# A change to a kernel

A Trainium2 kernel in raw Bass. Each change is traced through the code before it is run; then its result is given, and at the end why.

## The inputs

From the reference program:

~~~python
kernel_name = 'mk_adj_ffn_d1_adj_r2_4d13cf'
~~~

The reference program's inputs, by name, type and shape:

~~~text
x: float32 [16, 512, 128]
adj: float32 [512, 512]
L0_gnn_alpha_train: float32 [512]
L0_gnn_w: float32 [128, 128]
L0_gnn_d: float32 [128]
L0_gnn_fc_in_w: float32 [128, 128]
L0_gnn_fc_in_b: float32 [128]
L0_ffn_router_w: float32 [8, 128]
L0_ffn_w1: float32 [8, 341, 128]
L0_ffn_w2: float32 [8, 128, 341]
L0_ffn_w3: float32 [8, 341, 128]
~~~

## The kernel

This version passes the check below. Parts that the changes do not touch are left out, as marked.

~~~python
from contextlib import ExitStack
from math import comb
import numpy as np
import concourse.bass as bass
from concourse import mybir
F32 = mybir.dt.float32
F16 = mybir.dt.float16
U32 = mybir.dt.uint32
I32 = mybir.dt.int32
ALU = mybir.AluOpType
ACT = mybir.ActivationFunctionType
AX = mybir.AxisListType.X
P = 128
D = 128
N = 512
NC = N // P
NB = 16
TOKENS = NB * N
STEPS = 8
DT = 1.0 / STEPS
EPS = 1e-5
GB = 4
NG = NB // GB
GT = GB * NC
E = 8
HID = 341
HC = 3
SLOT = 256
CAP = TOKENS + SLOT
DUMMY = E * CAP
ROWS = DUMMY + SLOT
NTILES = (2 * TOKENS + E * (SLOT - 1)) // SLOT
NTAB = 80
UNROLL = 8
FIRST = 16
ROW = D + 1 + E
SA = [0, 10, 14, 12]
SV = [0, 6, 10]
SZ = 6
SW = 6
SU = 6
def p2(n):
    return float(2.0 ** n)
C_ID, C_IOM, C_EB, C_TOK, C_SCAN, C_BIN, C_TILE, C_ONE, C_END = np.cumsum(
# ... lines 45 to 60 left out
    pad = np.zeros((SLOT, ROW), np.uint32)
    pad[:, D] = TOKENS + np.arange(SLOT)
    return c, h, pad
def wait_apart(eng, sem, value, tiny):
    eng.wait_ge(sem, value)
    tiny()
class Steps:
    def __init__(self, eng, sem, index, per):
        self.eng, self.sem, self.base, self.per, self.n = eng, sem, index * per, per, 0
    def done(self, ins):
        self.n += 1
        return ins.then_inc(self.sem, 1)
    def wait(self):
        self.eng.wait_ge(self.sem, self.base + self.n)
    def wait_apart(self, tiny):
        wait_apart(self.eng, self.sem, self.base + self.n, tiny)
    def end(self):
        assert self.n == self.per, (self.n, self.per)
def gnn_moe_kernel(nc, x, adj, adj_t, alpha, w_t, d, fc_w, fc_b, router_t, w1_t, w3_t, w2_t, c32, c16, pad, out):
    with ExitStack() as ctx:
        def sb(name, shape, dt):
            return ctx.enter_context(nc.sbuf_tensor(name, shape, dt))
        def sem(name):
            return ctx.enter_context(nc.semaphore(name))
        slots = nc.dram_tensor("slots", (ROWS, ROW), U32, kind="Internal").ap()
        k32 = sb("k32", [P, C_END], F32)
        k16 = sb("k16", [P, 3 * P], F16)
        ident16, tri16, ones16 = k16[:, 0:P], k16[:, P:2 * P], k16[:, 2 * P:3 * P]
        ident32 = k32[:, C_ID:C_ID + P]
        X = sb("X", [P, (NB + 1) * NC, D], F32)
        stage = sb("stage", [P, 4096], F32)
        adjT = stage[:, 0:2048].rearrange("p (k n) -> p k n", k=NC)
        adjN = stage[:, 2048:4096].rearrange("p (k n) -> p k n", k=NC)
        B = sb("B", [P, 3, 2, NC, N], F16)
# ... lines 95 to 102 left out
        xn = sb("xn", [P, 2, NC, D], F32)
        Xh = sb("Xh", [P, 2, 2, NC, D], F16)
        XT = sb("XT", [P, 2, 2, N], F16)
        V = sb("V", [P, 2, 2, 2, N], F16)
# ... lines 107 to 109 left out
        Uf = sb("Uf", [P, 2, GB * D], F32)
        U = sb("U", [P, 2, NC, GB * D], F16)
# ... lines 112 to 125 left out
        XR = sb("XR", [P, 2, 2, NC, P], F16)
# ... lines 127 to 148 left out
        slotf = sb("slotf", [P, 2, GT], F32)
        idx = sb("idx", [P, 2, GT], U32)
        run = sb("run", [P, E], F32)
        tok = sb("tok", [P, GT], F32)
        cnt = sb("cnt", [P, 4, E], F32)
        cnti = sb("cnti", [P, 2, E], I32)
        padrow = sb("padrow", [P, E], I32)
# ... lines 156 to 162 left out
        ut = xn2[0:9].rearrange("p a k d -> p (a k d)")[:, 0:N]
        ind = stage[:, 0:3 * NTAB * E].rearrange("p (a t e) -> p a t e", a=3, t=NTAB)
        tabf = stage[:, 3 * NTAB * E:3 * NTAB * E + 6 * NTAB].rearrange("p (a t) -> p a t", a=6)
        tabi = stage[:, 3 * NTAB * E + 6 * NTAB:3 * NTAB * E + 12 * NTAB].bitcast(I32).rearrange("p (a t) -> p a t", a=6)
        Bw = B[:].rearrange("p a b k n -> p (a b k n)")
        at = [0]
        def carve(words16, dt, pattern, **k):
            a = Bw[:, at[0]:at[0] + words16]
            at[0] += words16
            if dt != F16:
                a = a.bitcast(dt)
            return a.rearrange(pattern, **k)
        XS = carve(UNROLL * 2 * 2 * ROW, U32, "p (r a w) -> p r a w", r=UNROLL, a=2)
        XSh, XSf = XS.bitcast(F16), XS.bitcast(F32)
        XTf = carve(2 * 2 * SLOT, F16, "p (r h s) -> p r h s", r=2, h=2)
        sil = carve(2 * 2 * HC * SLOT, F32, "p (r c s) -> p r c s", r=2, c=HC)
        hf = xn2[:].rearrange("p a k d -> p (a k d)")[:, 0:HC * SLOT].rearrange("p (c s) -> p c s", c=HC)
        Hh = carve(2 * 2 * HC * SLOT, F16, "p (r h c s) -> p r h c s", r=2, h=2, c=HC)
        Y = xn[:, :, 0:2, :]
        assert at[0] <= 3 * 2 * NC * N
        ps = ctx.enter_context(nc.psum_tensor("ps", [P, 8, 512], F32))
        psT = ps[:, 0, :].bitcast(F16).rearrange("p (h n) -> p h n", h=2)
        psR = ps[:, 7, :]
        S = {}
        def s(name):
            if name not in S:
                S[name] = sem(name)
            return S[name]
        x_rows = x.rearrange("b (k p) d -> p (b k) d", p=P)
        out_rows = out[0:TOKENS, :].rearrange("(t p) d -> p t d", p=P)
        def y_free(t, u):
            return FIRST + (32 * (t // 2) if isinstance(t, int) else 16 * t - 16 * (u % 2))
        def tiles_loop(eng, early, front, back):
            def step(t, u):
                if not isinstance(t, int) or t + 2 < NTILES:
                    early(t + 2, (u + 2) % UNROLL)
                if not isinstance(t, int) or t + 1 < NTILES:
                    front(t + 1, (u + 1) % UNROLL)
                back(t, u)
            early(0, 0)
            early(1, 1)
            front(0, 0)
            whole = (NTILES - 2) // UNROLL
            for u in range(UNROLL):
                step(u, u)
            with eng.Fori(1, whole) as i:
                for u in range(UNROLL):
                    step(i * UNROLL + u, u)
            for t in range(whole * UNROLL, NTILES):
                step(t, t % UNROLL)
        block = ctx.enter_context(nc.Block())
        @block.sync
        def _(sp):
# ... lines 216 to 231 left out
            sp.wait_ge(s("a_split"), 2)
            sp.dma_start(stage[:, 0:E * HID], w1_t).then_inc(s("in_f"), 16)
            sp.wait_ge(s("f_split"), 1)
            sp.dma_start(stage[:, 0:E * HID], w3_t).then_inc(s("in_f"), 16)
            sp.wait_ge(s("f_split"), 2)
            for c in range(HC):
                n = min(P, HID - c * P)
                sp.dma_start(stage[0:n, c * E * D:(c + 1) * E * D], w2_t[c * P:c * P + n, :]).then_inc(s("in_f"), 16)
            with sp.Fori(0, NG) as g:
                sp.wait_ge(s("x2_steps"), NC * (g + 1))
                sp.dma_start(out_rows[:, bass.ds(g * GT, GT), :], X[:, bass.ds(g * GT, GT), :]).then_inc(s("out_st"), 16)
            sp.wait_ge(s("out_st"), 16 * NG)
            sp.wait_ge(s("table"), 1)
            for e in range(E):
                r = sp.value_load(padrow[0:1, e:e + 1], min_val=0, max_val=DUMMY - SLOT)
                sp.dma_start(slots[bass.ds(r, SLOT), :], pad).then_inc(s("pad_st"), 16)
            sp.wait_ge(s("pad_st"), 16 * E)
            sp.wait_ge(s("added1"), FIRST)
            for q in range(NC):
                sp.wait_ge(s(f"moved{q}"), 16 * 2 * GB * NG)
            for t in range(UNROLL):
                r = sp.value_load(tabi[0:1, 0, t:t + 1], min_val=0, max_val=DUMMY)
                sp.dma_start(XS[:, t], slots[bass.ds(r, SLOT), :].rearrange("(p a) w -> p a w", a=2)).then_inc(s(f"xs{t}"), 16)
            with sp.Fori(1, NTILES // UNROLL) as i:
                for u in range(UNROLL):
                    sp.wait_ge(s(f"added{u % 2}"), FIRST + 16 * UNROLL * i - 16 * UNROLL + 32 * (u // 2 + 1))
                    r = sp.value_load(tabi[0:1, 0, bass.ds(i * UNROLL + u, 1)], min_val=0, max_val=DUMMY)
                    sp.dma_start(XS[:, u], slots[bass.ds(r, SLOT), :].rearrange("(p a) w -> p a w", a=2)).then_inc(s(f"xs{u}"), 16)
            for t in range(NTILES // UNROLL * UNROLL, NTILES):
                u = t % UNROLL
                sp.wait_ge(s(f"added{u % 2}"), FIRST + 32 * ((t - UNROLL) // 2 + 1))
                r = sp.value_load(tabi[0:1, 0, t:t + 1], min_val=0, max_val=DUMMY)
                sp.dma_start(XS[:, u], slots[bass.ds(r, SLOT), :].rearrange("(p a) w -> p a w", a=2)).then_inc(s(f"xs{u}"), 16)
            sp.wait_ge(s("added0"), FIRST + 32 * ((NTILES + 1) // 2))
            sp.wait_ge(s("added1"), FIRST + 32 * (NTILES // 2))
        @block.gpsimd
        def _(pool):
            tiny = lambda: nc.gpsimd.tensor_tensor(spare[:, 2:3], mhalf[:, 0:1], mhalf[:, 0:1], ALU.add).then_inc(s("tick"), 1)
            nc.gpsimd.memset(mhalf[:], -0.5).then_inc(s("mhalf"), 1)
            nc.gpsimd.memset(Uf[:, 0, :], 0.0).then_inc(s("zero_out"), 1)
            nc.gpsimd.memset(X[:, NB * NC:, :], 0.0).then_inc(s("zero_x"), 1)
            nc.gpsimd.memset(W1[:, :, :, HID:], 0.0)
            nc.gpsimd.memset(W3[:, :, :, HID:], 0.0)
            nc.gpsimd.memset(W2[:, :, :, HC - 1, :], 0.0).then_inc(s("zero_w"), 1)
            nc.gpsimd.memset(uall[:, :, 0:1], p2(SU)).then_inc(s("u0"), 1)
            pool.wait_ge(s("zero_out"), 1)
            nc.gpsimd.dma_start(out[TOKENS:TOKENS + SLOT, :].rearrange("(a p) d -> p a d", p=P),
                                Uf[:, 0, 0:2 * D].rearrange("p (a d) -> p a d", a=2)).then_inc(s("added0"), 16)
            nc.gpsimd.dma_start(slots[DUMMY:DUMMY + SLOT, :], pad).then_inc(s("added1"), 16)
            pool.wait_ge(s("mhalf"), 1)
            def ln1_rstd(b, q):
                pool.wait_ge(s("var"), b + 1)
                nc.gpsimd.tensor_tensor(rstd[:, q], var[:, q], mhalf[:], ALU.pow).then_inc(s("rstd"), 1)
            def ln1_lo(b, q):
                pool.wait_ge(s("xn_hi"), b + 1)
                nc.gpsimd.tensor_tensor(Xh[:, q, 1], xn[:, q], Xh[:, q, 0], ALU.subtract).then_inc(s("xn_split"), 1)
            def route(g):
                wait_apart(pool, s("route"), g + 2, tiny)
            def scatters(tiles):
                for tt in tiles:
                    for k in range(2):
                        nc.gpsimd.indirect_dma_start(
                            out=slots, out_offset=bass.IndirectOffsetOnAxis(ap=idx[:, k, tt:tt + 1], axis=0),
                            in_=pay[:, tt, :], in_offset=None).then_inc(s(f"moved{tt // GB}"), 16)
            def ln2_rstd(g, q):
                pool.wait_ge(s("var2"), NC * g + q + 1)
                nc.gpsimd.tensor_tensor(rstd2[:, q % 2], var2[:, q % 2], mhalf[:], ALU.pow).then_inc(s("rstd2"), 1)
            def bias_add(b):
                pool.wait_ge(s("xn_ready"), b + 1)
                nc.gpsimd.tensor_tensor(X[:, bass.ds(b * NC, NC), :], X[:, bass.ds(b * NC, NC), :], biasf[:],
                                        ALU.add).then_inc(s("x_bias"), 1)
            ln1_rstd(0, 0)
            ln1_lo(0, 0)
            pool.wait_ge(s("bias"), 1)
            def body(g, tail, moves):
                if moves:
                    route(g - 2)
                for j in range(GB):
                    b = g * GB + j
                    bias_add(b)
                    ln1_rstd(b + 1, (j + 1) % 2)
                    if moves and j < 2:
                        scatters(range(8 * j, 8 * j + 2))
                    ln1_lo(b + 1, (j + 1) % 2)
                    if moves and j == 0:
                        scatters(range(2, 8))
                    if moves and j == 1:
                        scatters(range(10, 12))
                    if tail and j == 1:
                        for q in range(NC):
                            ln2_rstd(g - 1, q)
                            if moves and q < 2:
                                scatters(range(12 + 2 * q, 14 + 2 * q))
            body(0, False, False)
            body(1, True, False)
            with pool.Fori(2, NG) as g:
                body(g, True, True)
            route(NG - 2)
            scatters(range(GT))
            for q in range(NC):
                ln2_rstd(NG - 1, q)
            route(NG - 1)
            scatters(range(GT))
            pool.wait_ge(s("table"), 1)
            pool.wait_ge(s("out_st"), 16 * NG)
            def add_tile(t, u, col):
                w0 = pool.value_load(tabi[0:1, 2, col], min_val=FIRST, max_val=32 * NTAB)
                w1 = pool.value_load(tabi[0:1, 3, col], min_val=FIRST, max_val=32 * NTAB)
                pool.wait_ge(s("added0"), w0)
                pool.wait_ge(s("added1"), w1)
                pool.wait_ge(s("tick"), NG + t)
                wait_apart(pool, s("y_ready"), t + 1, tiny)
                for a in range(2):
                    nc.gpsimd.indirect_dma_start(
                        out=out, out_offset=bass.IndirectOffsetOnAxis(ap=XS[:, u, a, D:D + 1], axis=0),
                        in_=Y[:, u % 2, a, :], in_offset=None, compute_op=ALU.add).then_inc(s(f"added{u % 2}"), 16)
            with pool.Fori(0, NTILES // UNROLL) as i:
                for u in range(UNROLL):
                    add_tile(i * UNROLL + u, u, bass.ds(i * UNROLL + u, 1))
# ... lines 351 to 353 left out
        def _(act):
            copy = lambda o, i, sc=1.0: nc.scalar.activation(o, i, ACT.Copy, scale=sc)
            act.wait_ge(s("in_a"), 32)
            nc.scalar.activation(sig, alf, ACT.Sigmoid).then_inc(s("sig"), 1)
            act.wait_ge(s("in_n"), 32)
            nc.scalar.activation(sigc[:], alfc[:], ACT.Sigmoid).then_inc(s("sig"), 1)
            def ln1_hi(b, q):
                act.wait_ge(s("xn_ready"), b + 1)
                copy(Xh[:, q, 0], xn[:, q]).then_inc(s("xn_hi"), 1)
            ln1_hi(0, 0)
            act.wait_ge(s("a_full"), 1)
            copy(B[:, 0, 0], adjT).then_inc(s("a_hi"), 1)
            act.wait_ge(s("a_full"), 2)
            copy(An[:, 0], adjN).then_inc(s("a_hi"), 1)
            for j in (1, 2):
                for i in range(NC):
                    act.wait_ge(s("pow_done"), (j - 1) * NC + i + 1)
                    copy(B[:, j, 0, i], ps[:, 4 + i, :], p2(SA[j + 1] - SA[1] - SA[j])).then_inc(s("pow_hi"), 1)
            def xt_evac(b, q):
                act.wait_ge(s("xt_done"), b + 1)
                copy(XT[:, q], psT).then_inc(s("xt_ready"), 1)
            def v_hi(b, q, r):
                act.wait_ge(s("v_done"), 2 * b + r + 1)
                copy(V[:, q, 0, r], ps[:, 1 + r, :], p2(SV[r + 1] - SA[r + 1])).then_inc(s("v_hi"), 1)
            def z_hi(b, j, cs):
                for c in cs:
                    act.wait_ge(s("z_done"), NC * b + c + 1)
                    z = ps[:, 3 + c % 2, 0:3 * D]
                    copy(Z2[:, 0, c, j, :], z[:, 0:D], p2(-SZ))
                    copy(Z1[:, c, j, :], z[:, D:2 * D], p2(-SZ)).then_inc(s("z_hi"), 1)
            def u_hi(g):
                for i in range(NC):
                    act.wait_ge(s("u_full"), NC * g + i + 1)
                    copy(U[:, 0, i], Uf[:, i % 2]).then_inc(s("u_hi"), 1)
            def ln2_hi(g, q, moved):
                act.wait_ge(s("xn2_ready"), NC * g + q + 1)
                if moved:
                    act.wait_ge(s(f"moved{q}"), 16 * 2 * GB * g)
                copy(payh[:, q * GB:(q + 1) * GB, 0:D], xn2[:, q % 2]).then_inc(s("xn2_hi"), 1)
            def rt_evac(g, q):
                act.wait_ge(s("rt_done"), NC * g + q + 1)
                copy(XR[:, q % 2].rearrange("p h t n -> p (h t n)"), ps[:, 5 + q % 2, :].bitcast(F16)).then_inc(s("rt_ready"), 1)
            def expo(g):
                act.wait_ge(s("dl_ready"), g + 1)
                nc.scalar.activation(ex[:], dl[:], ACT.Exp, scale=p2(-SW)).then_inc(s("ex_ready"), 1)
            def weights(k):
                if k < 2:
                    act.wait_ge(s("in_f"), 16 * (k + 1))
                    src = stage[:, 0:E * HID].rearrange("p (e h) -> p e h", e=E)
                    copy((W1, W3)[k][:, 0, :, 0:HID], src, p2(SW)).then_inc(s("f_hi"), 1)
                else:
                    act.wait_ge(s("in_f"), 16 * (2 + HC))
                    act.wait_ge(s("zero_w"), 1)
                    for c in range(HC):
                        n = min(P, HID - c * P)
                        src = stage[0:n, c * E * D:(c + 1) * E * D].rearrange("p (e d) -> p e d", e=E)
                        ins = copy(W2[0:n, 0, :, c, :], src, p2(SW))
                    ins.then_inc(s("f_hi"), 1)
            def body(g, tail, moved):
                for j in range(GB):
                    b = g * GB + j
                    xt_evac(b, j % 2)
                    if tail and j == 3:
                        rt_evac(g - 1, 2)
                        rt_evac(g - 1, 3)
                    v_hi(b, j % 2, 0)
                    if tail and j == 2:
                        ln2_hi(g - 1, 3, moved)
                    v_hi(b, j % 2, 1)
                    if j < 3:
                        ln1_hi(b + 1, (j + 1) % 2)
                    if tail and j == 0:
                        u_hi(g - 1)
                    if j:
                        z_hi(b - 1, j - 1, (0, 1))
                    if tail and j == 3:
                        expo(g - 1)
                    if j == 3:
                        ln1_hi(b + 1, (j + 1) % 2)
                    if j:
                        z_hi(b - 1, j - 1, (2, 3))
                    if tail and j == 1:
                        for q in range(3):
                            ln2_hi(g - 1, q, moved)
                    if tail and j == 2:
                        rt_evac(g - 1, 0)
                        rt_evac(g - 1, 1)
                    if not tail and j < 3:
                        weights(j)
                z_hi(g * GB + 3, 3, range(NC))
# ... lines 444 to 453 left out
            def xt(t, u):
                q = u % 2
                act.reg_load(expert[u], tabi[0:1, 1, t:t + 1] if isinstance(t, int) else tabi[0:1, 1, bass.ds(t, 1)])
                act.wait_ge(s("fx_done"), t + 1)
                copy(XTf[:, q], ps[:, 6, 0:SLOT].bitcast(F16).rearrange("p (h s) -> p h s", h=2)).then_inc(s("fx_ready"), 1)
            def silu(t, q):
                for c in range(HC):
                    act.wait_ge(s("h_done"), HC * t + c + 1)
                    nc.scalar.activation(sil[:, q, c], ps[:, HC * q + c, 0:SLOT], ACT.Silu,
                                         scale=p2(-SW)).then_inc(s("sil"), 1)
            expert = [act.alloc_register(f"act_expert{u}") for u in range(UNROLL)]
            def y_out(t, u):
                e = act.snap(expert[u], min_val=0, max_val=E - 1)
                act.wait_ge(s("y_done"), t + 1)
                if not (isinstance(t, int) and t < 2):
                    act.wait_ge(s(f"added{u % 2}"), y_free(t, u))
                for a in range(2):
                    ins = nc.scalar.activation(Y[:, u % 2, a], ps[:, 7, a * D:(a + 1) * D], ACT.Identity,
                                               scale=XSf[:, u, a, bass.ds(e + (D + 1), 1)])
                ins.then_inc(s("y_ready"), 1)
            act.wait_ge(s("table"), 1)
            tiles_loop(act, xt, lambda t, u: silu(t, u % 2), y_out)
        @block.vector
        def _(dve):
# ... lines 478 to 481 left out
            def ln_stats(rows, q, name, index, st, m, va, out_sem):
# ... lines 483 to 492 left out
                steps.wait()
                v.tensor_scalar(va_, m_[:, :, 1], EPS, None, ALU.add).then_inc(s(out_sem), 1)
                steps.end()
            def ln1_stats(b, q):
                ln_stats(lambda c: X[:, b * NC + c, :] if isinstance(b, int) else X[:, bass.ds(b * NC + c, 1), :].rearrange("p a d -> p (a d)"),
                         q, "ln1_st", b, stats, mv, var, "var")
            def ln1_norm(b, q):
                dve.wait_ge(s("rstd"), b + 1)
                for c in range(NC):
                    row = X[:, b * NC + c, :] if isinstance(b, int) else X[:, bass.ds(b * NC + c, 1), :].rearrange("p a d -> p (a d)")
                    ins = v.tensor_scalar(xn[:, q, c], row, mv[:, q, c, 0:1], rstd[:, q, c:c + 1], ALU.subtract, ALU.mult)
                ins.then_inc(s("xn_ready"), 1)
# ... lines 505 to 509 left out
            w.wait()
            v.tensor_scalar(wd, wt, dcol[:, 1:2], None, ALU.mult).then_inc(s("wd"), 1)
            dve.wait_ge(s("wp_done"), 1)
            v.scalar_tensor_tensor(Wp[:, 1], ps[:, 7, 0:D], DT, idt, ALU.mult, ALU.add).then_inc(s("wp"), 1)
            dve.wait_ge(s("wp_done"), 2)
            v.tensor_copy(Wp[:, 2], ps[:, 6, 0:D]).then_inc(s("wp"), 1)
# ... lines 516 to 519 left out
            dve.wait_ge(s("wp_done"), 4)
            v.tensor_copy(Wp[:, 5:9], ps[:, 4, 0:4 * D].rearrange("p (a d) -> p a d", a=4)).then_inc(s("wp"), 1)
            ln1_norm(0, 0)
            a = Steps(dve, s("a_steps"), 0, 2)
            dve.wait_ge(s("sig"), 1)
            for k in range(NC):
                blk = adjT[:, k, k * P:(k + 1) * P]
# ... lines 527 to 540 left out
            dve.wait_ge(s("a_hi"), 1)
            v.tensor_tensor(B[:, 0, 1], adjT, B[:, 0, 0], ALU.subtract).then_inc(s("a_split"), 1)
            dve.wait_ge(s("a_hi"), 2)
            v.tensor_tensor(An[:, 1], adjN, An[:, 0], ALU.subtract).then_inc(s("a_split"), 1)
            dve.wait_ge(s("in_c"), 32)
            w.done(v.tensor_scalar(wr16[:, 0], wr32[:], p2(SW), None, ALU.mult))
            w.wait()
            v.scalar_tensor_tensor(wr16[:, 1], wr32[:], p2(SW), wr16[:, 0], ALU.mult, ALU.subtract).then_inc(s("router"), 1)
            dve.wait_ge(s("fw_done"), 3)
            for p in range(9):
# ... lines 551 to 595 left out
            v.tensor_copy(biasf[:], ps[:, 6, :].rearrange("p (k d) -> p k d", k=NC)).then_inc(s("bias"), 1)
            v.tensor_copy(run[:], k32[:, C_EB:C_EB + E]).then_inc(s("route"), 1)
            w.done(v.tensor_copy(tok[:], k32[:, C_TOK:C_TOK + GT]))
            w.wait()
            dve.wait_ge(s("zero_x"), 1)
            dve.wait_ge(s("zero_out"), 1)
            dve.wait_ge(s("added0"), FIRST)
            def v_lo(b, q, r):
                dve.wait_ge(s("v_hi"), 2 * b + r + 1)
                v.scalar_tensor_tensor(V[:, q, 1, r], ps[:, 1 + r, :], p2(SV[r + 1] - SA[r + 1]), V[:, q, 0, r],
                                       ALU.mult, ALU.subtract).then_inc(s("v_split"), 1)
            def z_lo(b, j, cs):
                for c in cs:
                    if c == 0:
                        dve.wait_ge(s("x_bias"), b + 1)
                    dve.wait_ge(s("z_hi"), NC * b + c + 1)
                    z = ps[:, 3 + c % 2, 0:3 * D]
                    if isinstance(b, int):
                        row = X[:, b * NC + c, :]
                    else:
                        row = X[:, bass.ds(b * NC + c, 1), :].rearrange("p a d -> p (a d)")
                    v.scalar_tensor_tensor(row, z[:, 2 * D:3 * D], p2(-SZ), row, ALU.mult, ALU.add)
                    v.scalar_tensor_tensor(Z2[:, 1, c, j, :], z[:, 0:D], p2(-SZ), Z2[:, 0, c, j, :],
                                           ALU.mult, ALU.subtract).then_inc(s("z_split"), 1)
            def u_all(g):
                def lo(i):
                    dve.wait_ge(s("u_hi"), NC * g + i + 1)
                    v.tensor_tensor(U[:, 1, i], Uf[:, i % 2], U[:, 0, i], ALU.subtract).then_inc(s("u_lo"), 1)
                for i in range(NC):
                    dve.wait_ge(s("s2_done"), 2 * NC * g + i + 1)
                    if i >= 2:
                        dve.wait_ge(s("u_lo"), NC * g + i - 1)
                    v.scalar_tensor_tensor(Uf[:, i % 2], ps[:, 5 + i % 2, :], p2(-SA[3]), Z1[:, i].rearrange("p b d -> p (b d)"),
                                           ALU.mult, ALU.add).then_inc(s("u_full"), 1)
                    if i:
                        lo(i - 1)
                lo(NC - 1)
            def x2_chunk(g, q):
                st = Steps(dve, s("x2_steps"), g * NC + q, 1)
                dve.wait_ge(s("s2_done"), 2 * NC * g + NC + q + 1)
                rows = X[:, bass.ds(g * GT, GT), :].rearrange("p (b k) d -> p b k d", k=NC)[:, :, q, :]
                st.done(v.scalar_tensor_tensor(rows, ps[:, 5 + q % 2, :].rearrange("p (b d) -> p b d", b=GB), p2(-SA[3]), rows,
                                               ALU.mult, ALU.add))
                st.wait()
                row = lambda c: rows[:, c, :]
                ln_stats(row, q % 2, "ln2_st", g * NC + q, stats2, mv2, var2, "var2")
            def ln2_norm(g, q):
                rows = X[:, bass.ds(g * GT, GT), :].rearrange("p (b k) d -> p b k d", k=NC)[:, :, q, :]
                dve.wait_ge(s("rstd2"), NC * g + q + 1)
                for c in range(GB):
                    ins = v.tensor_scalar(xn2[:, q % 2, c], rows[:, c, :], mv2[:, q % 2, c, 0:1], rstd2[:, q % 2, c:c + 1],
                                          ALU.subtract, ALU.mult)
                ins.then_inc(s("xn2_ready"), 1)
            def ln2_lo(g, q):
                dve.wait_ge(s("xn2_hi"), NC * g + q + 1)
                v.tensor_tensor(payh[:, q * GB:(q + 1) * GB, D:2 * D], xn2[:, q % 2], payh[:, q * GB:(q + 1) * GB, 0:D],
                                ALU.subtract).then_inc(s("xn2_lo"), 1)
# ... lines 653 to 655 left out
            def first_choice(g):
                st = Steps(dve, s("first"), g, 4)
                dve.wait_ge(s("logits"), g + 1)
                st.done(v.tensor_reduce(mx[:], lg, AX, ALU.max))
                st.wait()
                v.tensor_tensor(dl[:], lg, wide(mx[:]), ALU.subtract).then_inc(s("dl_ready"), 1)
                dve.wait_ge(s("dl_ready"), g + 1)
                st.done(v.scalar_tensor_tensor(key[:], dl[:], 0.0, iom, ALU.is_equal, ALU.mult))
                st.wait()
                st.done(v.tensor_reduce(first[:], key[:], AX, ALU.min))
                st.wait()
                st.done(v.tensor_tensor(oh[:, 0], key[:], wide(first[:]), ALU.is_equal))
                st.end()
            def second_choice(g):
                st = Steps(dve, s("second"), g, 6)
                dve.wait_ge(s("ex_ready"), g + 1)
                dve.wait_ge(s("first"), 4 * (g + 1))
                st.done(v.scalar_tensor_tensor(rest[:], oh[:, 0], -2.0, ex[:], ALU.mult, ALU.add))
                st.wait()
                st.done(v.tensor_reduce(m2[:], rest[:], AX, ALU.max))
                v.tensor_reduce(ssum[:], ex[:], AX, ALU.add)
                st.wait()
                st.done(v.tensor_tensor(key[:], rest[:], wide(m2[:]), ALU.is_equal))
                st.wait()
                st.done(v.tensor_tensor(key[:], key[:], iom, ALU.mult))
                st.wait()
                st.done(v.tensor_reduce(first[:], key[:], AX, ALU.min))
                st.wait()
                st.done(v.tensor_tensor(oh[:, 1], key[:], wide(first[:]), ALU.is_equal))
                st.wait()
                v.tensor_tensor(M16[:].rearrange("p e t -> p t e"), oh[:, 0], oh[:, 1], ALU.add).then_inc(s("mask"), 1)
                st.end()
# ... lines 688 to 740 left out
            def body(g, tail):
                for j in range(GB):
                    b = g * GB + j
                    q, n = j % 2, (j + 1) % 2
                    v_lo(b, q, 0)
                    if j == GB - 1:
                        dve.wait_ge(s("in_x"), 16 * (min(g + 2, NG) if isinstance(g, int) else NG))
                    ln1_stats(b + 1, n)
                    if tail and j == 2:
                        ln2_norm(g - 1, 3)
                        ln2_lo(g - 1, 2)
                    v_lo(b, q, 1)
                    if tail and j == 2:
                        ln2_lo(g - 1, 3)
                    if j < 3:
                        ln1_norm(b + 1, n)
                    if tail and j == 0:
                        u_all(g - 1)
                    if j:
                        z_lo(b - 1, j - 1, (0,))
                    if tail and j == 3:
                        first_choice(g - 1)
                    if j:
                        z_lo(b - 1, j - 1, (1,))
                    if j == 3:
                        ln1_norm(b + 1, n)
                    if j:
                        z_lo(b - 1, j - 1, (2,))
                        z_lo(b - 1, j - 1, (3,))
                    if tail and j == 3:
                        second_choice(g - 1)
                    if tail and j == 1:
                        x2_chunk(g - 1, 0)
                        x2_chunk(g - 1, 1)
                        ln2_norm(g - 1, 0)
                        x2_chunk(g - 1, 2)
                        ln2_norm(g - 1, 1)
                        ln2_lo(g - 1, 0)
                        x2_chunk(g - 1, 3)
                        ln2_norm(g - 1, 2)
                        ln2_lo(g - 1, 1)
                    if not tail and j < 3:
                        weights(j)
                z_lo(g * GB + 3, 3, (0,))
                if tail:
                    gates(g - 1)
                z_lo(g * GB + 3, 3, (1, 2, 3))
                if tail:
                    place(g - 1)
            body(0, False)
            with dve.Fori(1, NG) as g:
                body(g, True)
            u_all(NG - 1)
            for q in range(NC):
                x2_chunk(NG - 1, q)
                if q:
                    ln2_norm(NG - 1, q - 1)
                    ln2_lo(NG - 1, q - 1)
            ln2_norm(NG - 1, NC - 1)
            ln2_lo(NG - 1, NC - 1)
            first_choice(NG - 1)
            second_choice(NG - 1)
            gates(NG - 1)
            place(NG - 1)
            st = Steps(dve, s("tab_steps"), 0, 14)
            first_row = k32[:, C_EB:C_EB + E]
            dve.wait_ge(s("route"), NG + 1)
            st.done(v.tensor_tensor(cnt[:, 0], run[:], first_row, ALU.subtract))
# ... lines 809 to 828 left out
            st.wait()
            v.tensor_scalar(tabf[:, 5], tile_no, cnt[:, 2, E - 1:E], 0.0, ALU.subtract, ALU.max).then_inc(s("unneeded"), 1)
            dve.wait_ge(s("unneeded"), 1)
            st.done(v.tensor_tensor(tabf[:, 2], tabf[:, 2], tabf[:, 5], ALU.add))
            st.wait()
            st.done(v.scalar_tensor_tensor(tabf[:, 3], tile_no, float(SLOT), tabf[:, 1], ALU.mult, ALU.add))
            v.tensor_scalar(tabi[:, 1], tabf[:, 0], float(E - 1), None, ALU.min)
            v.tensor_scalar(tabf[:, 4], tabf[:, 2], 1.0, None, ALU.add)
            st.done(v.tensor_copy(tabi[:, 4], tabf[:, 2]))
            st.wait()
            v.tensor_scalar(tabi[:, 0], tabf[:, 3], float(DUMMY), None, ALU.min)
            st.done(v.tensor_copy(tabi[:, 5], tabf[:, 4]))
            st.wait()
            st.done(v.tensor_scalar(tabi[:, 4:6], tabi[:, 4:6], 1, 5, ALU.logical_shift_right, ALU.logical_shift_left))
            st.wait()
            v.tensor_scalar(tabi[:, 2], tabi[:, 5], FIRST, None, ALU.add)
            v.tensor_scalar(tabi[:, 3], tabi[:, 4], FIRST, None, ALU.add).then_inc(s("table"), 1)
            st.end()
            def hidden(t, q):
                st = Steps(dve, s("hid"), t, 3 * HC)
# ... lines 849 to 862 left out
        def _(pe):
# ... lines 864 to 869 left out
            pe.wait_ge(s("wd"), 1)
            mm(ps[:, 7, 0:D], wd, wt, start=True, stop=True).then_inc(s("wp_done"), 1)
            pe.wait_ge(s("wp"), 1)
            mm(ps[:, 6, 0:D], Wp[:, 1], Wp[:, 1], start=True, stop=True).then_inc(s("wp_done"), 1)
# ... lines 874 to 990 left out
            def body(g, tail):
                for j in range(GB):
                    b = g * GB + j
                    xt(b, j % 2)
                    if tail and j == 3:
                        logits(g - 1, 0)
                        logits(g - 1, 1)
                        rt(g - 1, 2)
                        rt(g - 1, 3)
                    vv(b, j % 2)
                    if tail and j == 0:
                        s2(g - 1, False)
                    if tail and j == 3:
                        logits(g - 1, 2)
                        logits(g - 1, 3)
                    if j:
                        zz(b - 1, (j - 1) % 2)
                    if tail and j == 1:
                        s2(g - 1, True)
                    if tail and j == 2:
                        rt(g - 1, 0)
                        rt(g - 1, 1)
                zz(g * GB + 3, 1, (0, 1, 2))
                if tail:
                    prefix(g - 1)
                zz(g * GB + 3, 1, (3,))
# ... lines 1017 to 1075 left out
def kernel(x, adj, L0_gnn_alpha_train, L0_gnn_w, L0_gnn_d, L0_gnn_fc_in_w, L0_gnn_fc_in_b, L0_ffn_router_w,
# ... lines 1077 to 1080 left out
    c32, c16, pad = shape_constants()
    w1, w2, w3 = np.asarray(L0_ffn_w1), np.asarray(L0_ffn_w2), np.asarray(L0_ffn_w3)
# ... lines 1083 to 1100 left out
    args = [nc.dram_tensor(n, a.shape, mybir.dt.from_np(a.dtype), kind="ExternalInput").ap() for n, a in arrays.items()]
    out = nc.dram_tensor("out_rows", (TOKENS + SLOT, D), F32, kind="ExternalOutput").ap()
# ... lines 1103 to 1106 left out
~~~

## The check

Each version is built for the chip and then run in the instruction-level simulator with its race detector on. The run must end, and the outputs must be finite and agree with the reference within bounds. A version can fail by a data race, a semaphore race, a deadlock, NaN or inf, wrong values, a read of memory that it has not written, or a refusal by the build. The simulator fills memory that was never written with NaN and refuses most reads of bytes that still belong to an earlier tile.

## Change 1, to the kernel above

~~~diff
--- before.py
+++ after.py
@@ -32,8 +32,10 @@
 NTILES = (2 * TOKENS + E * (SLOT - 1)) // SLOT
 NTAB = 80
 UNROLL = 8
+NY = 4
 FIRST = 16
 ROW = D + 1 + E
+MOVED = 16 * 2 * GB
 SA = [0, 10, 14, 12]
 SV = [0, 6, 10]
 SZ = 6
@@ -87,7 +89,7 @@
         k16 = sb("k16", [P, 3 * P], F16)
         ident16, tri16, ones16 = k16[:, 0:P], k16[:, P:2 * P], k16[:, 2 * P:3 * P]
         ident32 = k32[:, C_ID:C_ID + P]
-        X = sb("X", [P, (NB + 1) * NC, D], F32)
+        X = sb("X", [P, (NB + 2) * NC, D], F32)
         stage = sb("stage", [P, 4096], F32)
         adjT = stage[:, 0:2048].rearrange("p (k n) -> p k n", k=NC)
         adjN = stage[:, 2048:4096].rearrange("p (k n) -> p k n", k=NC)
@@ -149,6 +151,7 @@
         slotf = sb("slotf", [P, 2, GT], F32)
         idx = sb("idx", [P, 2, GT], U32)
         run = sb("run", [P, E], F32)
+        run3 = sb("run3", [P, E], F32)
         tok = sb("tok", [P, GT], F32)
         cnt = sb("cnt", [P, 4, E], F32)
         cnti = sb("cnti", [P, 2, E], I32)
@@ -163,7 +166,7 @@
         ut = xn2[0:9].rearrange("p a k d -> p (a k d)")[:, 0:N]
         ind = stage[:, 0:3 * NTAB * E].rearrange("p (a t e) -> p a t e", a=3, t=NTAB)
         tabf = stage[:, 3 * NTAB * E:3 * NTAB * E + 6 * NTAB].rearrange("p (a t) -> p a t", a=6)
-        tabi = stage[:, 3 * NTAB * E + 6 * NTAB:3 * NTAB * E + 12 * NTAB].bitcast(I32).rearrange("p (a t) -> p a t", a=6)
+        tabi = stage[:, 3 * NTAB * E + 6 * NTAB:3 * NTAB * E + (9 + NY) * NTAB].bitcast(I32).rearrange("p (a t) -> p a t", a=3 + NY)
         Bw = B[:].rearrange("p a b k n -> p (a b k n)")
         at = [0]
         def carve(words16, dt, pattern, **k):
@@ -178,7 +181,7 @@
         sil = carve(2 * 2 * HC * SLOT, F32, "p (r c s) -> p r c s", r=2, c=HC)
         hf = xn2[:].rearrange("p a k d -> p (a k d)")[:, 0:HC * SLOT].rearrange("p (c s) -> p c s", c=HC)
         Hh = carve(2 * 2 * HC * SLOT, F16, "p (r h c s) -> p r h c s", r=2, h=2, c=HC)
-        Y = xn[:, :, 0:2, :]
+        Y = xn[:].rearrange("p q (r a) d -> p (q r) a d", a=2)
         assert at[0] <= 3 * 2 * NC * N
         ps = ctx.enter_context(nc.psum_tensor("ps", [P, 8, 512], F32))
         psT = ps[:, 0, :].bitcast(F16).rearrange("p (h n) -> p h n", h=2)
@@ -191,7 +194,7 @@
         x_rows = x.rearrange("b (k p) d -> p (b k) d", p=P)
         out_rows = out[0:TOKENS, :].rearrange("(t p) d -> p t d", p=P)
         def y_free(t, u):
-            return FIRST + (32 * (t // 2) if isinstance(t, int) else 16 * t - 16 * (u % 2))
+            return FIRST + (32 * (t // NY) if isinstance(t, int) else 32 // NY * (t - u % NY))
         def tiles_loop(eng, early, front, back):
             def step(t, u):
                 if not isinstance(t, int) or t + 2 < NTILES:
@@ -246,24 +249,25 @@
                 r = sp.value_load(padrow[0:1, e:e + 1], min_val=0, max_val=DUMMY - SLOT)
                 sp.dma_start(slots[bass.ds(r, SLOT), :], pad).then_inc(s("pad_st"), 16)
             sp.wait_ge(s("pad_st"), 16 * E)
-            sp.wait_ge(s("added1"), FIRST)
-            for q in range(NC):
-                sp.wait_ge(s(f"moved{q}"), 16 * 2 * GB * NG)
+            for n in (2, 3):
+                sp.wait_ge(s(f"added{n}"), FIRST)
+            def load_tile(col, u, u_free=None):
+                r = sp.value_load(tabi[0:1, 0, col], min_val=0, max_val=DUMMY)
+                moved = sp.value_load(tabi[0:1, 2, col], min_val=MOVED, max_val=NG * MOVED)
+                if u_free is not None:
+                    sp.wait_ge(s(f"added{u % NY}"), u_free)
+                for q in range(NC):
+                    sp.wait_ge(s(f"moved{q}"), moved)
+                sp.dma_start(XS[:, u], slots[bass.ds(r, SLOT), :].rearrange("(p a) w -> p a w", a=2)).then_inc(s(f"xs{u}"), 16)
             for t in range(UNROLL):
-                r = sp.value_load(tabi[0:1, 0, t:t + 1], min_val=0, max_val=DUMMY)
-                sp.dma_start(XS[:, t], slots[bass.ds(r, SLOT), :].rearrange("(p a) w -> p a w", a=2)).then_inc(s(f"xs{t}"), 16)
+                load_tile(slice(t, t + 1), t)
             with sp.Fori(1, NTILES // UNROLL) as i:
                 for u in range(UNROLL):
-                    sp.wait_ge(s(f"added{u % 2}"), FIRST + 16 * UNROLL * i - 16 * UNROLL + 32 * (u // 2 + 1))
-                    r = sp.value_load(tabi[0:1, 0, bass.ds(i * UNROLL + u, 1)], min_val=0, max_val=DUMMY)
-                    sp.dma_start(XS[:, u], slots[bass.ds(r, SLOT), :].rearrange("(p a) w -> p a w", a=2)).then_inc(s(f"xs{u}"), 16)
+                    load_tile(bass.ds(i * UNROLL + u, 1), u, FIRST + 32 * (UNROLL // NY * (i - 1) + u // NY + 1))
             for t in range(NTILES // UNROLL * UNROLL, NTILES):
-                u = t % UNROLL
-                sp.wait_ge(s(f"added{u % 2}"), FIRST + 32 * ((t - UNROLL) // 2 + 1))
-                r = sp.value_load(tabi[0:1, 0, t:t + 1], min_val=0, max_val=DUMMY)
-                sp.dma_start(XS[:, u], slots[bass.ds(r, SLOT), :].rearrange("(p a) w -> p a w", a=2)).then_inc(s(f"xs{u}"), 16)
-            sp.wait_ge(s("added0"), FIRST + 32 * ((NTILES + 1) // 2))
-            sp.wait_ge(s("added1"), FIRST + 32 * (NTILES // 2))
+                load_tile(slice(t, t + 1), t % UNROLL, FIRST + 32 * ((t - UNROLL) // NY + 1))
+            for n in range(NY):
+                sp.wait_ge(s(f"added{n}"), FIRST + 32 * ((NTILES + NY - 1 - n) // NY))
         @block.gpsimd
         def _(pool):
             tiny = lambda: nc.gpsimd.tensor_tensor(spare[:, 2:3], mhalf[:, 0:1], mhalf[:, 0:1], ALU.add).then_inc(s("tick"), 1)
@@ -275,9 +279,10 @@
             nc.gpsimd.memset(W2[:, :, :, HC - 1, :], 0.0).then_inc(s("zero_w"), 1)
             nc.gpsimd.memset(uall[:, :, 0:1], p2(SU)).then_inc(s("u0"), 1)
             pool.wait_ge(s("zero_out"), 1)
-            nc.gpsimd.dma_start(out[TOKENS:TOKENS + SLOT, :].rearrange("(a p) d -> p a d", p=P),
-                                Uf[:, 0, 0:2 * D].rearrange("p (a d) -> p a d", a=2)).then_inc(s("added0"), 16)
-            nc.gpsimd.dma_start(slots[DUMMY:DUMMY + SLOT, :], pad).then_inc(s("added1"), 16)
+            for a in range(2):
+                nc.gpsimd.dma_start(out[TOKENS + a * P:TOKENS + (a + 1) * P, :], Uf[:, 0, 0:D]).then_inc(s(f"added{a}"), 16)
+                nc.gpsimd.dma_start(slots[DUMMY + a * P:DUMMY + (a + 1) * P, :], pad[a * P:(a + 1) * P, :]).then_inc(
+                    s(f"added{2 + a}"), 16)
             pool.wait_ge(s("mhalf"), 1)
             def ln1_rstd(b, q):
                 pool.wait_ge(s("var"), b + 1)
@@ -302,49 +307,52 @@
                                         ALU.add).then_inc(s("x_bias"), 1)
             ln1_rstd(0, 0)
             ln1_lo(0, 0)
+            ln1_rstd(1, 1)
             pool.wait_ge(s("bias"), 1)
             def body(g, tail, moves):
                 if moves:
                     route(g - 2)
                 for j in range(GB):
                     b = g * GB + j
+                    ln1_lo(b + 1, (j + 1) % 2)
+                    ln1_rstd(b + 2, j % 2)
+                    if moves and j == 0:
+                        scatters(range(0, 3))
+                    if moves and j == 1:
+                        scatters(range(6, 8))
                     bias_add(b)
-                    ln1_rstd(b + 1, (j + 1) % 2)
-                    if moves and j < 2:
-                        scatters(range(8 * j, 8 * j + 2))
-                    ln1_lo(b + 1, (j + 1) % 2)
                     if moves and j == 0:
-                        scatters(range(2, 8))
+                        scatters(range(3, 6))
                     if moves and j == 1:
-                        scatters(range(10, 12))
+                        scatters(range(8, 10))
                     if tail and j == 1:
-                        for q in range(NC):
-                            ln2_rstd(g - 1, q)
-                            if moves and q < 2:
-                                scatters(range(12 + 2 * q, 14 + 2 * q))
+                        ln2_rstds(g - 1, moves)
+            def ln2_rstds(g, moves):
+                for q in range(NC):
+                    ln2_rstd(g, q)
+                    if moves:
+                        scatters(((10,), (11,), (12, 13), (14, 15))[q])
             body(0, False, False)
             body(1, True, False)
             with pool.Fori(2, NG) as g:
                 body(g, True, True)
             route(NG - 2)
-            scatters(range(GT))
-            for q in range(NC):
-                ln2_rstd(NG - 1, q)
+            scatters(range(0, 10))
+            ln2_rstds(NG - 1, True)
             route(NG - 1)
             scatters(range(GT))
             pool.wait_ge(s("table"), 1)
             pool.wait_ge(s("out_st"), 16 * NG)
             def add_tile(t, u, col):
-                w0 = pool.value_load(tabi[0:1, 2, col], min_val=FIRST, max_val=32 * NTAB)
-                w1 = pool.value_load(tabi[0:1, 3, col], min_val=FIRST, max_val=32 * NTAB)
-                pool.wait_ge(s("added0"), w0)
-                pool.wait_ge(s("added1"), w1)
+                before = [pool.value_load(tabi[0:1, 3 + n, col], min_val=FIRST, max_val=32 * NTAB) for n in range(NY)]
+                for n in range(NY):
+                    pool.wait_ge(s(f"added{n}"), before[n])
                 pool.wait_ge(s("tick"), NG + t)
                 wait_apart(pool, s("y_ready"), t + 1, tiny)
                 for a in range(2):
                     nc.gpsimd.indirect_dma_start(
                         out=out, out_offset=bass.IndirectOffsetOnAxis(ap=XS[:, u, a, D:D + 1], axis=0),
-                        in_=Y[:, u % 2, a, :], in_offset=None, compute_op=ALU.add).then_inc(s(f"added{u % 2}"), 16)
+                        in_=Y[:, u % NY, a, :], in_offset=None, compute_op=ALU.add).then_inc(s(f"added{u % NY}"), 16)
             with pool.Fori(0, NTILES // UNROLL) as i:
                 for u in range(UNROLL):
                     add_tile(i * UNROLL + u, u, bass.ds(i * UNROLL + u, 1))
@@ -388,7 +396,7 @@
             def ln2_hi(g, q, moved):
                 act.wait_ge(s("xn2_ready"), NC * g + q + 1)
                 if moved:
-                    act.wait_ge(s(f"moved{q}"), 16 * 2 * GB * g)
+                    act.wait_ge(s(f"moved{q}"), MOVED * g)
                 copy(payh[:, q * GB:(q + 1) * GB, 0:D], xn2[:, q % 2]).then_inc(s("xn2_hi"), 1)
             def rt_evac(g, q):
                 act.wait_ge(s("rt_done"), NC * g + q + 1)
@@ -416,24 +424,23 @@
                     if tail and j == 3:
                         rt_evac(g - 1, 2)
                         rt_evac(g - 1, 3)
+                    if tail and j == 2:
+                        ln2_hi(g - 1, 2, moved)
+                    ln1_hi(b + 1, (j + 1) % 2)
                     v_hi(b, j % 2, 0)
+                    v_hi(b, j % 2, 1)
                     if tail and j == 2:
                         ln2_hi(g - 1, 3, moved)
-                    v_hi(b, j % 2, 1)
-                    if j < 3:
-                        ln1_hi(b + 1, (j + 1) % 2)
                     if tail and j == 0:
                         u_hi(g - 1)
                     if j:
                         z_hi(b - 1, j - 1, (0, 1))
                     if tail and j == 3:
                         expo(g - 1)
-                    if j == 3:
-                        ln1_hi(b + 1, (j + 1) % 2)
                     if j:
                         z_hi(b - 1, j - 1, (2, 3))
                     if tail and j == 1:
-                        for q in range(3):
+                        for q in range(2):
                             ln2_hi(g - 1, q, moved)
                     if tail and j == 2:
                         rt_evac(g - 1, 0)
@@ -465,10 +472,10 @@
             def y_out(t, u):
                 e = act.snap(expert[u], min_val=0, max_val=E - 1)
                 act.wait_ge(s("y_done"), t + 1)
-                if not (isinstance(t, int) and t < 2):
-                    act.wait_ge(s(f"added{u % 2}"), y_free(t, u))
+                if not (isinstance(t, int) and t < NY):
+                    act.wait_ge(s(f"added{u % NY}"), y_free(t, u))
                 for a in range(2):
-                    ins = nc.scalar.activation(Y[:, u % 2, a], ps[:, 7, a * D:(a + 1) * D], ACT.Identity,
+                    ins = nc.scalar.activation(Y[:, u % NY, a], ps[:, 7, a * D:(a + 1) * D], ACT.Identity,
                                                scale=XSf[:, u, a, bass.ds(e + (D + 1), 1)])
                 ins.then_inc(s("y_ready"), 1)
             act.wait_ge(s("table"), 1)
@@ -520,6 +527,7 @@
             dve.wait_ge(s("wp_done"), 4)
             v.tensor_copy(Wp[:, 5:9], ps[:, 4, 0:4 * D].rearrange("p (a d) -> p a d", a=4)).then_inc(s("wp"), 1)
             ln1_norm(0, 0)
+            ln1_stats(1, 1)
             a = Steps(dve, s("a_steps"), 0, 2)
             dve.wait_ge(s("sig"), 1)
             for k in range(NC):
@@ -599,7 +607,8 @@
             w.wait()
             dve.wait_ge(s("zero_x"), 1)
             dve.wait_ge(s("zero_out"), 1)
-            dve.wait_ge(s("added0"), FIRST)
+            for a in range(2):
+                dve.wait_ge(s(f"added{a}"), FIRST)
             def v_lo(b, q, r):
                 dve.wait_ge(s("v_hi"), 2 * b + r + 1)
                 v.scalar_tensor_tensor(V[:, q, 1, r], ps[:, 1 + r, :], p2(SV[r + 1] - SA[r + 1]), V[:, q, 0, r],
@@ -742,43 +751,40 @@
                 for j in range(GB):
                     b = g * GB + j
                     q, n = j % 2, (j + 1) % 2
+                    if tail and j == 2:
+                        ln2_norm(g - 1, 2)
+                        ln1_norm(b + 1, n)
+                        ln2_lo(g - 1, 2)
+                    else:
+                        ln1_norm(b + 1, n)
                     v_lo(b, q, 0)
-                    if j == GB - 1:
+                    if j == 2:
                         dve.wait_ge(s("in_x"), 16 * (min(g + 2, NG) if isinstance(g, int) else NG))
-                    ln1_stats(b + 1, n)
+                    ln1_stats(b + 2, q)
                     if tail and j == 2:
                         ln2_norm(g - 1, 3)
-                        ln2_lo(g - 1, 2)
                     v_lo(b, q, 1)
-                    if tail and j == 2:
-                        ln2_lo(g - 1, 3)
-                    if j < 3:
-                        ln1_norm(b + 1, n)
                     if tail and j == 0:
                         u_all(g - 1)
                     if j:
                         z_lo(b - 1, j - 1, (0,))
+                    if tail and j == 2:
+                        ln2_lo(g - 1, 3)
                     if tail and j == 3:
                         first_choice(g - 1)
                     if j:
-                        z_lo(b - 1, j - 1, (1,))
-                    if j == 3:
-                        ln1_norm(b + 1, n)
-                    if j:
-                        z_lo(b - 1, j - 1, (2,))
-                        z_lo(b - 1, j - 1, (3,))
+                        z_lo(b - 1, j - 1, (1, 2, 3))
                     if tail and j == 3:
                         second_choice(g - 1)
                     if tail and j == 1:
                         x2_chunk(g - 1, 0)
                         x2_chunk(g - 1, 1)
                         ln2_norm(g - 1, 0)
+                        ln2_lo(g - 1, 0)
                         x2_chunk(g - 1, 2)
                         ln2_norm(g - 1, 1)
-                        ln2_lo(g - 1, 0)
+                        ln2_lo(g - 1, 1)
                         x2_chunk(g - 1, 3)
-                        ln2_norm(g - 1, 2)
-                        ln2_lo(g - 1, 1)
                     if not tail and j < 3:
                         weights(j)
                 z_lo(g * GB + 3, 3, (0,))
@@ -791,18 +797,25 @@
             with dve.Fori(1, NG) as g:
                 body(g, True)
             u_all(NG - 1)
-            for q in range(NC):
-                x2_chunk(NG - 1, q)
-                if q:
-                    ln2_norm(NG - 1, q - 1)
-                    ln2_lo(NG - 1, q - 1)
-            ln2_norm(NG - 1, NC - 1)
-            ln2_lo(NG - 1, NC - 1)
+            x2_chunk(NG - 1, 0)
+            x2_chunk(NG - 1, 1)
+            ln2_norm(NG - 1, 0)
+            ln2_lo(NG - 1, 0)
+            x2_chunk(NG - 1, 2)
+            ln2_norm(NG - 1, 1)
+            ln2_lo(NG - 1, 1)
+            x2_chunk(NG - 1, 3)
+            for q in (2, 3):
+                ln2_norm(NG - 1, q)
+                ln2_lo(NG - 1, q)
+            st = Steps(dve, s("saved"), 0, 1)
+            st.done(v.tensor_copy(run3[:], run[:]))
+            st.wait()
             first_choice(NG - 1)
             second_choice(NG - 1)
             gates(NG - 1)
             place(NG - 1)
-            st = Steps(dve, s("tab_steps"), 0, 14)
+            st = Steps(dve, s("tab_steps"), 0, 19)
             first_row = k32[:, C_EB:C_EB + E]
             dve.wait_ge(s("route"), NG + 1)
             st.done(v.tensor_tensor(cnt[:, 0], run[:], first_row, ALU.subtract))
@@ -832,17 +845,27 @@
             st.done(v.tensor_tensor(tabf[:, 2], tabf[:, 2], tabf[:, 5], ALU.add))
             st.wait()
             st.done(v.scalar_tensor_tensor(tabf[:, 3], tile_no, float(SLOT), tabf[:, 1], ALU.mult, ALU.add))
+            st.wait()
             v.tensor_scalar(tabi[:, 1], tabf[:, 0], float(E - 1), None, ALU.min)
-            v.tensor_scalar(tabf[:, 4], tabf[:, 2], 1.0, None, ALU.add)
-            st.done(v.tensor_copy(tabi[:, 4], tabf[:, 2]))
-            st.wait()
             v.tensor_scalar(tabi[:, 0], tabf[:, 3], float(DUMMY), None, ALU.min)
-            st.done(v.tensor_copy(tabi[:, 5], tabf[:, 4]))
-            st.wait()
-            st.done(v.tensor_scalar(tabi[:, 4:6], tabi[:, 4:6], 1, 5, ALU.logical_shift_right, ALU.logical_shift_left))
-            st.wait()
-            v.tensor_scalar(tabi[:, 2], tabi[:, 5], FIRST, None, ALU.add)
-            v.tensor_scalar(tabi[:, 3], tabi[:, 4], FIRST, None, ALU.add).then_inc(s("table"), 1)
+            for n in range(NY):
+                ins = v.tensor_scalar(tabi[:, 3 + n], tabf[:, 2], float(NY - 1 - n), None, ALU.add)
+            st.done(ins)
+            st.wait()
+            waits = tabi[:, 3:3 + NY]
+            st.done(v.tensor_scalar(waits, waits, NY.bit_length() - 1, 5, ALU.logical_shift_right, ALU.logical_shift_left))
+            st.done(v.tensor_scalar(tabf[:, 3], tabf[:, 3], float(SLOT), None, ALU.add))
+            st.wait()
+            st.done(v.tensor_scalar(waits, waits, FIRST, None, ALU.add))
+            st.done(v.tensor_tensor(ind[:, 0], tabf[:, 3].unsqueeze(2).to_broadcast([P, NTAB, E]), over(run3[:]), ALU.is_le))
+            st.wait()
+            st.done(v.tensor_reduce(tabf[:, 5], ind[:, 0], AX, ALU.add))
+            st.wait()
+            st.done(v.tensor_tensor(tabf[:, 5], tabf[:, 5], tabf[:, 0], ALU.add))
+            st.wait()
+            st.done(v.tensor_scalar(tabf[:, 5], tabf[:, 5], float(E - 1), 0.0, ALU.subtract, ALU.max))
+            st.wait()
+            v.tensor_scalar(tabi[:, 2], tabf[:, 5], -float(MOVED), float(NG * MOVED), ALU.mult, ALU.add).then_inc(s("table"), 1)
             st.end()
             def hidden(t, q):
                 st = Steps(dve, s("hid"), t, 3 * HC)
~~~

### Trace

1. Hunks in order.
- Constants: `NY = 4`, `MOVED = 128`.
- `X` gains four 128-column rows (2048 bytes a partition); `run3` adds 32 bytes.
- `tabi` goes from 6 to 7 rows; `Y` becomes four slots over all of `xn`; `y_free` is re-derived.
- SP: `load_tile` reads a per-tile `moved` threshold; `added0..3` replace two semaphores.
- Pool: the zero and dummy DMAs are split over `added0..3`; `ln1_lo`/`ln1_rstd` are reordered, with `ln1_rstd` one batch ahead; scatters are redistributed; `add_tile` waits on four values.
- ACT: `ln1_hi` and `ln2_hi` move; `y_out` uses four slots.
- DVE: extra `ln1_stats(1, 1)`, stats two batches ahead, norms first, the tail unrolled, `run3` saved, table code rewritten with 19 steps.

2. Shapes. `tabi` spans stage columns 2400 to 1920+13*80=2960, which is 560 = 7*80. `xn` `[P,2,4,D]` as `p (q r) a d` has strides 512 and 256 for q and r, so they merge into four slots of 256. The complete SBUF sum cannot be formed, because allocations are left out; growth is 2080 bytes.

3. Step count. Old visible `done` calls from the `tabf[:, 2]` add on: 5. New: `tabf2`, `tabf3`, `ins`, shift, `tabf3`+SLOT, FIRST add, `ind`, reduce, tensor_tensor, subtract/max = 10. 14+5=19 satisfies `end()`.

4. Wait table. Row 3+n is (x+3-n)>>2<<5, plus 16; `NY.bit_length() - 1` is 2. For x=5: n=0 gives 2 (tiles 0,4), n=1..3 give 1 each. That is the number of tiles below 5 on each semaphore. The operands are int32 in SBUF, as in the old shift. Is `tabf[:, 3]` overwritten before `tabi[:, 0]` reads it? `st.done(ins)` and `st.wait()` lie between, closing it.

5. Early-load threshold. Does `run3` really describe three groups? `tensor_copy(run3[:], run[:])` precedes `place(NG - 1)`, and `st.wait()` follows. Is the copy ordered after the write of `run` in `place(NG-2)`? Pool `route(NG-2)` waits `route` >= 4 before `ln2_rstds(NG-1, True)`; DVE `ln2_norm` waits `rstd2`, then copies. That closes the RAW.
For a tile of expert ex, end = start+256. Experts above ex all satisfy end <= run3, since CAP=8448 exceeds 8192 rows by a slot; those below never do; ex does when the tile is full. The sum with `tabf[:, 0]`, minus 7, gives 0 or 1. The threshold is 512 or 384. Unneeded tiles start at DUMMY or later, get at most 1, and read rows that only `added2/3` cover, which SP awaits. The definition of `tabf0` and of `over` is in left-out lines; `min(tabf0, E-1)` supports the reading.

6. Can `moved{q}` >= 384 be met by group 3's increments while a group 2 scatter is in flight? The Trainium skill's DMA page warns of exactly this sharing. Group 3's scatters need `route` >= 5, which needs DVE after `xn2_hi`, and `ln2_hi` waits `moved{q}` >= `MOVED * g` = 384 first. The tail call is left out, but the helper carries that wait. All 24 group 0 to 2 scatters on q have landed before a group 3 one is issued.

7. Do early loads race with group 3 scatters into `slots`? A full tile's rows lie below `run3`, and group 3 writes at or above it. Pads already go in beside scatters at disjoint rows, and `pad_st` is awaited. XS overlays `B`: `table` follows the last routing, which follows PE's last `s2`, so `B` is dead. `pay` and `idx` are not overlaid by the printed carves.

8. Y and XS reuse. `y_out` tile 4 waits `added0` >= 16+32; tile 13 (u=5): 8*(13-1)=96, plus 16, i.e. three tiles 1, 5, 9. Tile 70: 32*17, correct. SP tile 8: 16+32*(0+0+1)=48, tile 0 added; tile 13: 16+32*2, tiles 1 and 5. Final waits: 18, 18, 18, 17 tiles, total 71. Tile t+4's adds follow `y_ready`, which followed tile t's full count, so no value is ambiguous. Repeated tokens: same-expert tiles hold distinct tokens; other experts wait through `before`; an unneeded tile has x=t and waits for everything, which protects the dummy output rows.

9. Initial DMAs. Each of `added0..3` gets 16 once. `Uf` is reused by `u_all` after DVE waits both `added0` and `added1`. SP awaits 2 and 3; adds await all four.

10. LN1 pipeline. `ln1_stats` indices: 0, 1, then b+2 = 2..17, contiguous, so `Steps` bases agree. Group crossing: j=2 reads batch 4g+4 after `in_x` 16*(g+2) in `body(0)` and 16*NG in the `Fori`. Batches 16 and 17 are X rows 64..71, zeroed by `X[:, NB * NC:, :]` and awaited through `zero_x`.
WAR on `mv[q]`/`var[q]`: `ln1_norm(b+1)` waited `rstd` before stats(b+2). WAR on `xn[n]`: norm(b+1) waits for rstd(b+1), which Pool issues after lo(b-1) and lo(b); each Q7 core runs in order and completion needs all cores, so those reads are over. ACT's read is closed by lo's `xn_hi` wait.

11. `ln1_hi(b+1)` now precedes `v_hi(b)`. Does PE still read `Xh[n]` for b-1? It follows `xt_evac(b)`, and PE issues `xt(b)` after `vv(b-1)`; matmuls complete in program order by the tensor page of the Trainium skill. `zz(b-1)` already ran beside the old `ln1_hi` placement for j<3, which had no order after it, and its printed companions feed on XT and V; its body is not printed.

12. Deadlock walk, g=2, b=8. j=0: Pool lo(9) needs norm(9), whose rstd was issued at the previous j; rstd(10) needs stats(10), after `v_lo(8, 0)`, which needs ACT `v_hi` after `ln1_hi(9)`. No cycle. j=1: scatters 0..7 are issued by the rstd(11) point, then 8,9; ACT hi(0), hi(1) need moved0, moved1. DVE chunk2 follows lo(0), so Pool rstd2(2) is reachable; chunk3 follows lo(1), so rstd2(3) too; then 14,15 go. j=2: hi(2) needs tiles 8..11, issued; hi(3) needs 12..15, issued. DVE lo(3) comes after z_lo(0), and ACT hi(3) comes before z_hi(0,1): consistent.
`xn2[0]`: norm(2) follows lo(0), which awaited hi(0). `xn2[1]` is the same with lo(1).

13. Tail. The DVE order unrolls to the old one. Pool issues tiles 0..9, then 10 and 11 around rstd2(0) and (1), so moved2 completes before hi(2) must pass; 14,15 need chunk3, which follows lo(1). It terminates.

14. Registers: `add_tile` loads four per tile instead of two, 60 calls in all; the allocator's limit is not visible, a remaining build risk beside the SBUF sum.

15. Weighing: no fault is established. The riskiest new access is the early `XS` load at `moved` = 384, closed by the `MOVED * g` wait in `ln2_hi` and by `run3` bounding full tiles. The forecast is that this version passes, with residual risk in left-out lines and build limits.

Verdict before the run: it passes the check (chance of passing: 80 in 100).

### Result

The version passed the check.

## Why change 1 passed

A near version failed with a semaphore race:

~~~text
SemaphoreRace: Pool (I-1587) increments semaphore 125:added0 from 48 to 64 and is not ordered after SP (I-9913)'s wait for it >= 48, which can be met by Pool (I-1497) (incremented it to 32), Pool (I-1500) (incremented it to 48) and also by Pool (I-1500) (incremented it to 48) and this update: on hardware the wait may pass after either.
~~~

From that version to this one (the hunks that bear on the fault; 5 others are left out):

~~~diff
--- before.py
+++ after.py
@@ -33,4 +33,5 @@
 NTAB = 80
 UNROLL = 8
+NY = 4
 FIRST = 16
 ROW = D + 1 + E
@@ -194,5 +195,5 @@
         out_rows = out[0:TOKENS, :].rearrange("(t p) d -> p t d", p=P)
         def y_free(t, u):
-            return FIRST + (32 * (t // 2 - 1) if isinstance(t, int) else 16 * t - 16 * (u % 2) - 32)
+            return FIRST + (32 * (t // NY) if isinstance(t, int) else 32 // NY * (t - u % NY))
         def tiles_loop(eng, early, front, back):
             def step(t, u):
@@ -249,12 +250,13 @@
                 sp.dma_start(slots[bass.ds(r, SLOT), :], pad).then_inc(s("pad_st"), 16)
             sp.wait_ge(s("pad_st"), 16 * E)
-            sp.wait_ge(s("added1"), FIRST)
+            for n in (2, 3):
+                sp.wait_ge(s(f"added{n}"), FIRST)
             def load_tile(col, u, u_free=None):
                 r = sp.value_load(tabi[0:1, 0, col], min_val=0, max_val=DUMMY)
-                moved = sp.value_load(tabi[0:1, 4, col], min_val=MOVED, max_val=NG * MOVED)
+                moved = sp.value_load(tabi[0:1, 2, col], min_val=MOVED, max_val=NG * MOVED)
+                if u_free is not None:
+                    sp.wait_ge(s(f"added{u % NY}"), u_free)
                 for q in range(NC):
                     sp.wait_ge(s(f"moved{q}"), moved)
-                if u_free is not None:
-                    sp.wait_ge(s(f"added{u % 2}"), u_free)
                 sp.dma_start(XS[:, u], slots[bass.ds(r, SLOT), :].rearrange("(p a) w -> p a w", a=2)).then_inc(s(f"xs{u}"), 16)
             for t in range(UNROLL):
@@ -262,9 +264,9 @@
             with sp.Fori(1, NTILES // UNROLL) as i:
                 for u in range(UNROLL):
-                    load_tile(bass.ds(i * UNROLL + u, 1), u, FIRST + 16 * UNROLL * i - 16 * UNROLL + 32 * (u // 2 + 1))
+                    load_tile(bass.ds(i * UNROLL + u, 1), u, FIRST + 32 * (UNROLL // NY * (i - 1) + u // NY + 1))
             for t in range(NTILES // UNROLL * UNROLL, NTILES):
-                load_tile(slice(t, t + 1), t % UNROLL, FIRST + 32 * ((t - UNROLL) // 2 + 1))
-            sp.wait_ge(s("added0"), FIRST + 32 * ((NTILES + 1) // 2))
-            sp.wait_ge(s("added1"), FIRST + 32 * (NTILES // 2))
+                load_tile(slice(t, t + 1), t % UNROLL, FIRST + 32 * ((t - UNROLL) // NY + 1))
+            for n in range(NY):
+                sp.wait_ge(s(f"added{n}"), FIRST + 32 * ((NTILES + NY - 1 - n) // NY))
         @block.gpsimd
         def _(pool):
@@ -342,8 +345,7 @@
             pool.wait_ge(s("out_st"), 16 * NG)
             def add_tile(t, u, col):
-                w0 = pool.value_load(tabi[0:1, 2, col], min_val=FIRST, max_val=32 * NTAB)
-                w1 = pool.value_load(tabi[0:1, 3, col], min_val=FIRST, max_val=32 * NTAB)
-                pool.wait_ge(s("added0"), w0)
-                pool.wait_ge(s("added1"), w1)
+                before = [pool.value_load(tabi[0:1, 3 + n, col], min_val=FIRST, max_val=32 * NTAB) for n in range(NY)]
+                for n in range(NY):
+                    pool.wait_ge(s(f"added{n}"), before[n])
                 pool.wait_ge(s("tick"), NG + t)
                 wait_apart(pool, s("y_ready"), t + 1, tiny)
@@ -351,5 +353,5 @@
                     nc.gpsimd.indirect_dma_start(
                         out=out, out_offset=bass.IndirectOffsetOnAxis(ap=XS[:, u, a, D:D + 1], axis=0),
-                        in_=Y[:, u % 4, a, :], in_offset=None, compute_op=ALU.add).then_inc(s(f"added{u % 2}"), 16)
+                        in_=Y[:, u % NY, a, :], in_offset=None, compute_op=ALU.add).then_inc(s(f"added{u % NY}"), 16)
             with pool.Fori(0, NTILES // UNROLL) as i:
                 for u in range(UNROLL):
@@ -471,8 +473,8 @@
                 e = act.snap(expert[u], min_val=0, max_val=E - 1)
                 act.wait_ge(s("y_done"), t + 1)
-                if not (isinstance(t, int) and t < 4):
-                    act.wait_ge(s(f"added{u % 2}"), y_free(t, u))
+                if not (isinstance(t, int) and t < NY):
+                    act.wait_ge(s(f"added{u % NY}"), y_free(t, u))
                 for a in range(2):
-                    ins = nc.scalar.activation(Y[:, u % 4, a], ps[:, 7, a * D:(a + 1) * D], ACT.Identity,
+                    ins = nc.scalar.activation(Y[:, u % NY, a], ps[:, 7, a * D:(a + 1) * D], ACT.Identity,
                                                scale=XSf[:, u, a, bass.ds(e + (D + 1), 1)])
                 ins.then_inc(s("y_ready"), 1)
@@ -843,16 +846,16 @@
             st.wait()
             st.done(v.scalar_tensor_tensor(tabf[:, 3], tile_no, float(SLOT), tabf[:, 1], ALU.mult, ALU.add))
+            st.wait()
             v.tensor_scalar(tabi[:, 1], tabf[:, 0], float(E - 1), None, ALU.min)
-            v.tensor_scalar(tabf[:, 4], tabf[:, 2], 1.0, None, ALU.add)
-            st.done(v.tensor_copy(tabi[:, 4], tabf[:, 2]))
-            st.wait()
             v.tensor_scalar(tabi[:, 0], tabf[:, 3], float(DUMMY), None, ALU.min)
+            for n in range(NY):
+                ins = v.tensor_scalar(tabi[:, 3 + n], tabf[:, 2], float(NY - 1 - n), None, ALU.add)
+            st.done(ins)
+            st.wait()
+            waits = tabi[:, 3:3 + NY]
+            st.done(v.tensor_scalar(waits, waits, NY.bit_length() - 1, 5, ALU.logical_shift_right, ALU.logical_shift_left))
             st.done(v.tensor_scalar(tabf[:, 3], tabf[:, 3], float(SLOT), None, ALU.add))
-            st.done(v.tensor_copy(tabi[:, 5], tabf[:, 4]))
-            st.wait()
-            st.done(v.tensor_scalar(tabi[:, 4:6], tabi[:, 4:6], 1, 5, ALU.logical_shift_right, ALU.logical_shift_left))
-            st.wait()
-            v.tensor_scalar(tabi[:, 2], tabi[:, 5], FIRST, None, ALU.add)
-            st.done(v.tensor_scalar(tabi[:, 3], tabi[:, 4], FIRST, None, ALU.add))
+            st.wait()
+            st.done(v.tensor_scalar(waits, waits, FIRST, None, ALU.add))
             st.done(v.tensor_tensor(ind[:, 0], tabf[:, 3].unsqueeze(2).to_broadcast([P, NTAB, E]), over(run3[:]), ALU.is_le))
             st.wait()
~~~

The easiest place to break is sharing an `added` semaphore between tiles whose adds can overlap.

The near version had four Y slots but only `added{u % 2}`. `if not (isinstance(t, int) and t < 4)` let tile 2 skip the wait in `y_out`. Tiles 0 and 2 both increment `added0`. SP's wait before reloading tile 0's XS slot is `FIRST + 32` = 48. The message shows that wait >= 48 beside Pool updates to 32 and 48, then I-1587 from 48 to 64, not ordered after it. Likely I-1497 and I-1500 are tile 0's two adds and I-1587 is tile 2's first.

Here the slot and the semaphore both go by `u % NY`. The next tile on `added0` is tile 4. Its `y_out` waits for `FIRST + 32 * (t // NY)` = 48, and its adds wait for `y_ready`. So no increment past 48 can start before tile 0's two adds have all counted.

The deciding rule is behind the message: an increment that could also meet a wait must be ordered after the wait or after the increments that the wait counts. The DMA page of the Trainium skill supplies the chip reason: two DMAs in flight on one semaphore can fill a count before the earlier has landed, so each in-flight slot needs its own.

The trace in hindsight. The forecast was right. Step 8 decided it: tile t+4's adds follow `y_ready`, "which followed tile t's full count". Step 6 closed the same question for `moved{q}`: 24 scatters, 384.

Step 12 is false in one place. Step 12 says "scatters 0..7 are issued by the rstd(11) point". Tiles 0..5 are; `scatters(range(6, 8))` comes just after `ln1_rstd(b + 2, j % 2)`. Its finding of no cycle stands, since 6 and 7 still precede `bias_add(b)`.

Steps 5, 7, 8 (the unneeded tiles) and 11 rested partly on left-out lines: the meaning of `tabf[:, 0]`, `over`, the row placement, `tabf[:, 2]` and PE's reads. The pass settles the doubts of steps 2 and 14 on space and registers for this build.

To carry over. When a ring of output slots read by DMA grows, give each slot its own completion semaphore, or check that the next increment on a shared one follows the full count of the previous tile. Recount every threshold on it, including those loaded from a table.
